# A change to a kernel

A Trainium2 kernel in raw Bass. Each change is traced through the code before it is run; then its result is given, and at the end why.

## The inputs

From the reference program:

~~~python
kernel_name = 'mk_hybrid_d1_jaxref_r8_0edd76'
~~~

The reference program's inputs, by name, type and shape:

~~~text
L0_attn_a_hidden_states: float32 [4, 512, 512]
L0_attn_a_Wqkv: float32 [512, 544]
L0_attn_a_Wo: float32 [512, 512]
L0_attn_b_wq: float32 [512, 4096]
L0_attn_b_wk: float32 [512, 1024]
L0_attn_b_wv: float32 [512, 1024]
L0_attn_b_wo: float32 [4096, 512]
L0_ffn_c1_w: float32 [16, 512]
L0_ffn_c2_w: float32 [1792, 16]
L0_ffn_w1: float32 [1792, 512]
L0_ffn_w2t: float32 [1792, 512]
~~~

## The kernel

This version passes the check below. Parts that the changes do not touch are left out, as marked.

~~~python
from contextlib import ExitStack
import concourse.bass as bass
import numpy as np
from concourse import mybir
F32 = mybir.dt.float32
F32R = mybir.dt.float32r
BF16 = mybir.dt.bfloat16
ALU = mybir.AluOpType
ACT = mybir.ActivationFunctionType
AX = mybir.AxisListType
P = 128
NB, S, D = 4, 512, 512
DT = D // P
# ... lines 14 to 16 left out
INTER, SPARSE, RANK = 1792, 32, 16
IT = INTER // P
CH = 256
NCH = INTER // CH
CBLK = 2 * CH // SPARSE
CROWS = 96
def f32(ap):
    return ap.bitcast(F32)
# ... lines 25 to 30 left out
class Chain:
    def __init__(self, e, sem, before=0):
        self.e, self.sem, self.before, self.n = e, sem, before, 0
    def __call__(self, instruction):
        self.n += 1
        instruction.then_inc(self.sem, 1)
        self.e.wait_ge(self.sem, self.before + self.n)
def ffn(nc, tag, drams, xt, consts, out=None, rank=None):
    c1, c2, w1, w2t = drams
    ident, identb, ones, rev = consts
    with ExitStack() as st:
        sb, ps, sem = sb_in(nc, st), ps_in(nc, st), sem_in(nc)
        with ExitStack() as early:
            w1_raw, w2_raw = (sb_in(nc, early)(f"{tag}{x}_raw", [P, IT, D]) for x in ("w1", "w2"))
        w1l, w2l = (sb(f"{tag}{x}_low", [P, IT, D], F32R) for x in ("w1", "w2"))
        w1h, w2h = (sb(f"{tag}{x}_high", [P, IT, D], F32R) for x in ("w1", "w2"))
        with ExitStack() as early:
            c1_raw = sb_in(nc, early)(f"{tag}c1_raw", [P, DT, CROWS])
        c1l, c1h = (sb(f"{tag}c1_{x}", [P, DT, CROWS], F32R) for x in ("low", "high"))
        c2s = sb(f"{tag}c2_stacked", [CROWS, INTER], F32R)
        zh, zl = (sb(f"{tag}z_{x}", [P, DT, S], F32R) for x in ("high", "low"))
        zf = sb(f"{tag}z", [P, DT, S])
        tmp = [sb(f"{tag}ln_tmp{i}", [P, S]) for i in range(3)]
        ts = sb(f"{tag}t_stacked", [CROWS, S], F32R)
        eq = sb(f"{tag}is_max", [P, CBLK, SPARSE], BF16)
        mx = sb(f"{tag}block_max", [P, CBLK])
        first = sb(f"{tag}first_max", [P, CBLK], BF16)
        mask = sb(f"{tag}mask", [P, 2, ST, CH], BF16)
        mts = sb(f"{tag}mask_turned", [P, 2, 2, S], BF16)
        hm = sb(f"{tag}hidden", [P, S])
        with ExitStack() as early:
            c2_raw = sb_in(nc, early)(f"{tag}c2_raw", [CROWS, INTER])
        hh, hl = (sb(f"{tag}hidden_{x}", [P, 2, S], F32R) for x in ("high", "low"))
        acc = ps(f"{tag}acc", [P, DT, S])
        hp = [ps(f"{tag}hidden_sum{i}", [P, S]) for i in range(2)]
        aux = [ps(f"{tag}aux{i}", [P, S]) for i in range(2)]
        first_squares = [x.bitcast(F32)[:, k * S:(k + 1) * S] for x in
                         (mask[:, :].rearrange("p a t c -> p (a t c)"), mts[:, :].rearrange("p a j t -> p (a j t)"))
                         for k in range(2)]
        c_in, c_high, c_low = (sem(f"{tag}c_{x}") for x in ("landed", "high_ready", "low_ready"))
        w_in = [sem(f"{tag}w_landed{i}") for i in range(NCH)]
# ... lines 72 to 77 stand in the diff
        t_high = sem(f"{tag}t_high_written")
        dve_step, pool_step, act_step = sem(f"{tag}dve_step"), sem(f"{tag}pool_step"), sem(f"{tag}act_step")
        mask_ready = sem(f"{tag}mask_half_ready")
        h_full, h_masked = sem(f"{tag}hidden_sum_full"), sem(f"{tag}hidden_masked")
        hh_ready, hl_ready = sem(f"{tag}hidden_high_ready"), sem(f"{tag}hidden_low_ready")
        h_used, acc_added = sem(f"{tag}hidden_used"), sem(f"{tag}acc_added")
        x_summed, sq_ready, sq_added = sem(f"{tag}x_summed"), sem(f"{tag}square_ready"), sem(f"{tag}square_added")
        y0_ready, z_ready = sem(f"{tag}rsqrt_seed_ready"), sem(f"{tag}z_ready")
        zh_ready, zl_ready = sem(f"{tag}z_high_ready"), sem(f"{tag}z_low_ready")
        order = [("I", 0), ("I", 1)]
        for c in range(NCH):
            order += [("M", c)] + ([("I", 2 * c + 2), ("I", 2 * c + 3)] if c + 1 < NCH else [])
            order += [("mean", 0)] * (c == 1) + [("var", 0)] * (c == 4)
        order += [("T", 0)]
        BEFORE = ["mean", "var", "T"]
        HALF = len(order) // 2
        assert len(order) % 2 == 0
        def use(it, what, i=0):
            uses = order if not last_batch(it) else [x for x in order if x[0] in "IM"]
            n = BEFORE.index(what) if it is None else uses.index((what, i)) + len(BEFORE)
            return n % 2, (0 if it is None else it * HALF) + n // 2 + 1
        def last_batch(it):
            return isinstance(it, int) and it == NB - 1
        def aux_write(e, it, what, i=0):
            k, n = use(it, what, i)
            if not isinstance(n, int) or n > 1:
                e.wait_ge(aux_free[k], n - 1)
            return aux[k], aux_full[k]
        def aux_read(e, it, what, i=0):
# ... lines 107 to 109 left out
        def aux_done(e, it, what, i=0):
# ... lines 111 to 114 left out
        def of_ln(it, per):
            return 0 if it is None else (it + 1) * per
        def batch_after(it):
            return 0 if it is None else it + 1
# ... lines 119 to 125 left out
        def _(e):
            def load_weights(i):
                two = slice(2 * i, 2 * i + 2)
                e.dma_start(w1_raw[:, two], w1[:, two]).then_inc(w_in[i], 16)
                e.dma_start(w2_raw[:, two], w2t[:, two]).then_inc(w_in[i], 16)
            if rank is not None:
                e.dma_start(tmp[2][:, 0:SPARSE], rank).then_inc(rank_in, 16)
            e.dma_start(c1_raw[:, :, :], c1).then_inc(c_in, 16)
            e.dma_start(c2_raw[:, :], c2).then_inc(c_in, 16)
            for i in range(NCH):
                load_weights(i)
            if out is not None:
                for b in range(NB - 1):
                    here = slice(b * S, (b + 1) * S)
                    e.wait_ge(acc_added, b + 1)
                    e.dma_start(out[:, :, here], xt[:, :, here]).then_inc(stored, 16)
                for d in range(DT):
                    e.wait_ge(acc_added, NB + d)
                    e.dma_start(out[:, d, (NB - 1) * S:], xt[:, d, (NB - 1) * S:]).then_inc(stored, 16)
                e.wait_ge(stored, 16 * (NB - 1 + DT))
        @block.tensor
        def _(e):
            def mean(it):
                bank, full = aux_write(e, it, "mean")
                e.wait_ge(x_summed, it + 1)
                e.matmul(bank[:, :], ones[:, :], tmp[2][:, :], start=True, stop=True).then_inc(full, 1)
            def var(it):
                bank, full = aux_write(e, it, "var")
                e.wait_ge(sq_added, it * 3 + 3)
                e.matmul(bank[:, :], ones[:, :], tmp[2][:, :], start=True, stop=True).then_inc(full, 1)
            def first_mean():
                bank, full = aux_write(e, None, "mean")
                for d in range(DT):
                    mm = e.matmul(bank[:, :], ones[:, :], xt[:, d, 0:S], start=d == 0, stop=d == DT - 1)
                mm.then_inc(full, 1)
            def first_var():
                bank, full = aux_write(e, None, "var")
                for d in range(DT):
                    e.wait_ge(first_squared, d + 1)
                    mm = e.matmul(bank[:, :], ones[:, :], first_squares[d], start=d == 0, stop=d == DT - 1)
                mm.then_inc(full, 1)
# ... lines 167 to 179 stand in the diff
                    aux_done(e, it - 1 if not first_batch(it) else None, "T")
                    if first_batch(it):
                        e.wait_ge(c_low, 2)
                for half in halves:
                    bank, full = aux_write(e, it, "I", 2 * c + half)
                    for k in range(2):
                        t = 2 * half + k
                        mm = e.matmul(bank[:, k * CH:(k + 1) * CH], ts[:, t * P:(t + 1) * P],
                                      c2s[:, c * CH:(c + 1) * CH], start=True, stop=True)
                    mm.then_inc(full, 1)
            def turn_masks(it, c):
                e.wait_ge(mask_ready, it * 2 * NCH + 2 * c + 2)
                bank, full = aux_write(e, it, "M", c)
                turned = bank[:, :].bitcast(BF16).rearrange("p (j t) -> p j t", j=2)
                for j in range(2):
                    for t in range(ST):
                        mm = e.transpose(turned[:, j, t * P:(t + 1) * P],
                                         mask[:, c % 2, t, j * P:(j + 1) * P], identb[:, :])
                mm.then_inc(full, 1)
            def up(it, j):
                e.wait_ge(h_masked, it * IT + j + 1)
                if first_batch(it):
                    e.wait_ge(w1_low, j // 2 + 1)
                for d in range(DT):
                    for n, (w, z) in enumerate([(w1h, zh), (w1h, zl), (w1l, zh)]):
                        mm = e.matmul(hp[j % 2][:, :], w[:, j, d * P:(d + 1) * P], z[:, d, :],
# ... lines 206 to 219 left out
            def body(it, first, last):
                router_scores(it, 0)
                for c in range(NCH):
                    up(it, 2 * c)
                    if c == 0:
                        up(it, 1)
                    else:
                        if c == 1:
                            router_scores(it, 1, [1])
                        down(it, 2 * c - 2)
                    turn_masks(it, c)
                    if c + 1 < NCH:
                        router_scores(it, c + 1, [0])
                    if c:
                        up(it, 2 * c + 1)
                        if c + 1 < NCH:
                            router_scores(it, c + 1, [1])
                        down(it, 2 * c - 1)
                    if c == 1 and not last:
                        mean(it)
                    if c == 4 and not last:
                        var(it)
                down(it, IT - 2)
                if not last:
                    router_first(it)
                down(it, IT - 1)
# ... lines 246 to 252 stand in the diff
            def centre(it):
                bank, free = aux_read(e, it, "mean")
                e.tensor_tensor(zf[:, :, :], xt[:, :, bass.ts(batch_after(it), S)],
                                bank[:, :].unsqueeze(1).broadcast_to([P, DT, S]), ALU.subtract).then_inc(free, 1)
            def first_centre():
                bank, free = aux_read(e, None, "mean")
                for d in range(DT):
                    e.tensor_tensor(zf[:, d], xt[:, d, 0:S], bank[:, :], ALU.subtract).then_inc(first_centred, 1)
                e.wait_ge(first_centred, DT)
                e.sem_inc(free, 1)
            def variance(it):
                bank, free = aux_read(e, it, "var")
                e.tensor_scalar(tmp[0][:, :], bank[:, :], LN_EPS, None, ALU.add).then_inc(free, 1)
            def normalise(it, chain):
                e.wait_ge(y0_ready, of_ln(it, 1) + 1)
                chain(e.scalar_tensor_tensor(tmp[2][:, :], tmp[0][:, :], -0.5, tmp[1][:, :], ALU.mult, ALU.mult))
                chain(e.tensor_tensor(tmp[2][:, :], tmp[2][:, :], tmp[1][:, :], ALU.mult))
# ... lines 270 to 275 stand in the diff
                    e.tensor_tensor(zl[:, d], zf[:, d], f32(zh[:, d]), ALU.subtract).then_inc(zl_ready, 1)
            def stack_t(it):
                e.wait_ge(t_high, of_ln(it, 1) + 1)
                bank, free = aux_read(e, it, "T")
                e.tensor_tensor(ts[32:64, :], bank[32:64, :], f32(ts[32:64, :]), ALU.subtract).then_inc(free, 1)
            def find_max(it, c, half, chain):
                bank, free = aux_read(e, it, "I", 2 * c + half)
                scores = bank[:, :].rearrange("p (g k) -> p g k", k=SPARSE)
                chain(e.tensor_reduce(mx[:, :], scores, AX.X, ALU.max))
                e.tensor_tensor(eq[:, :, :], scores, mx[:, :].unsqueeze(2).broadcast_to([P, CBLK, SPARSE]),
                                ALU.is_equal).then_inc(free, 1)
                aux_done(e, it, "I", 2 * c + half)
                chain(e.tensor_tensor(eq[:, :, :], eq[:, :, :],
                                      rev[:, :].unsqueeze(1).broadcast_to([P, CBLK, SPARSE]), ALU.mult))
                chain(e.tensor_reduce(first[:, :], eq[:, :, :], AX.X, ALU.max))
                if c >= 2:
                    k, n = use(it, "M", c - 2)
                    e.wait_ge(aux_full[k], n)
                out = mask[:, c % 2, 2 * half:2 * half + 2, :].rearrange("p t (g k) -> p (t g) k", k=SPARSE)
                e.tensor_tensor(out, eq[:, :, :], first[:, :].unsqueeze(2).broadcast_to([P, CBLK, SPARSE]),
                                ALU.is_equal).then_inc(mask_ready, 1)
            def keep_hidden(it, j):
                aux_done(e, it, "M", j // 2)
                e.wait_ge(h_full, it * IT + j + 1)
                e.wait_ge(hl_ready, it * IT + j)
                e.scalar_tensor_tensor(hm[:, :], hp[j % 2][:, :], 0.0, mts[:, j // 2 % 2, j % 2, :],
                                       ALU.max, ALU.mult).then_inc(h_masked, 1)
            def add_out(it):
                e.wait_ge(h_used, it * IT + IT + 2)
                here = xt[:, :, bass.ts(it, S)]
                e.tensor_tensor(here, here, acc[:, :, :], ALU.add).then_inc(acc_added, 1)
            def body(it, first, last):
                chain = Chain(e, dve_step, it * (3 * 2 * NCH + 3) + 3)
                find_max(it, 0, 0, chain)
                find_max(it, 0, 1, chain)
                if not first:
                    add_out(it - 1)
                for c in range(NCH):
                    if c == 2 and not last:
                        centre(it)
                    if c == 5 and not last:
                        variance(it)
                    for half in range(2):
                        keep_hidden(it, 2 * c + half)
                        if c + 1 < NCH:
                            find_max(it, c + 1, half, chain)
                    if c == 5 and not last:
                        normalise(it, chain)
                if not last:
                    low_z(it)
                    stack_t(it)
            e.sem_inc(h_masked, 2)
            if rank is not None:
# ... lines 329 to 341 stand in the diff
            e.wait_ge(h_used, NB * IT + 2)
            for d in range(DT):
                here = xt[:, d, (NB - 1) * S:]
                e.tensor_tensor(here, here, acc[:, d], ALU.add).then_inc(acc_added, 1)
        @block.scalar
        def _(e):
            def square(it, d):
                if d == 0:
                    aux_done(e, it, "mean")
                if d >= 2:
                    e.wait_ge(sq_added, it * 3 + 1)
                e.activation(tmp[d % 2][:, :], zf[:, d], ACT.Square).then_inc(sq_ready, 1)
            def seed(it):
                k, n = use(it, "var")
                aux_done(e, it, "var")
                e.activation(tmp[1][:, :], tmp[0][:, :], ACT.Ln).then_inc(act_step, 1)
# ... lines 358 to 367 stand in the diff
                e.copy(w1h[:, 2 * i:2 * i + 2], w1_raw[:, 2 * i:2 * i + 2]).then_inc(w1_high, 1)
            def high_w2(i):
                e.wait_ge(w_in[i], 32)
                e.copy(w2h[:, 2 * i:2 * i + 2], w2_raw[:, 2 * i:2 * i + 2]).then_inc(w2_high, 1)
            def high_t(it):
                bank, _ = aux_read(e, it, "T")
                e.copy(ts[:, :], bank[0:CROWS, :]).then_inc(t_high, 1)
            def body(it, first, last):
                for c in range(NCH):
                    e.wait_ge(h_masked, it * IT + max(2 * c, 0))
                    bank, free = aux_read(e, it, "M", c)
                    e.copy(mts[:, c % 2], bank[:, :].bitcast(BF16).rearrange("p (j t) -> p j t", j=2))\
                        .then_inc(free, 1)
                    for j in (2 * c, 2 * c + 1):
                        e.wait_ge(h_masked, it * IT + j + 3)
# ... lines 383 to 389 stand in the diff
                    if c == 2:
                        square(it, 0)
                        square(it, 1)
                    if c == 3:
                        square(it, 2)
                        square(it, 3)
                    if c == 5:
                        seed(it)
# ... lines 398 to 413 stand in the diff
        def _(e):
            def sum_x(it, chain):
                e.wait_ge(z_ready, it + 1)
                if not first_batch(it):
                    e.wait_ge(acc_added, it - 1)
                here = xt[:, :, bass.ts(batch_after(it), S)]
                chain(e.tensor_tensor(tmp[2][:, :], here[:, 0], here[:, 1], ALU.add))
                chain(e.tensor_tensor(tmp[2][:, :], tmp[2][:, :], here[:, 2], ALU.add))
                e.tensor_tensor(tmp[2][:, :], tmp[2][:, :], here[:, 3], ALU.add).then_inc(x_summed, 1)
            def sum_squares(it, n):
                e.wait_ge(sq_ready, it * DT + n + 2)
                if n:
                    e.wait_ge(sq_added, it * 3 + n)
                e.tensor_tensor(tmp[2][:, :], tmp[0][:, :] if n == 0 else tmp[2][:, :], tmp[(n + 1) % 2][:, :],
                                ALU.add).then_inc(sq_added, 1)
            def low_hidden(it, j):
                e.wait_ge(hh_ready, it * IT + j + 1)
                e.tensor_tensor(hl[:, j % 2], hm[:, :], f32(hh[:, j % 2]), ALU.subtract).then_inc(hl_ready, 1)
            def body(it, first, last):
                if not last:
                    sum_x(it, Chain(e, pool_step, it * 2))
                for c in range(NCH):
# ... lines 436 to 442 stand in the diff
                    if c == 3 and not last:
                        sum_squares(it, 1)
                        sum_squares(it, 2)
            def low_w1(i):
                e.wait_ge(w1_high, i + 1)
                e.tensor_tensor(w1l[:, 2 * i:2 * i + 2], w1_raw[:, 2 * i:2 * i + 2], f32(w1h[:, 2 * i:2 * i + 2]), ALU.subtract).then_inc(w1_low, 1)
# ... lines 449 to 455 stand in the diff
PAIRS = AH // 2
HG = AH // 4
KV = 48
VROWS = 80
R_QHI, R_QLO, R_BIAS, R_MAX, R_QHI2, R_ZERO = 0, 16, 32, 38, 40, 56
LAG = 3
def unit_base(qt):
    return HG * qt * (qt + 1) // 2
def causal_attention(nc, drams, x, eye_and_ones, xt, consts, tables):
    ident, identb, ones = consts[:3]
    after, before, q_rows, k_rows = tables
    wqkv, wo = drams
    with ExitStack() as st:
        sb, ps, sem = sb_in(nc, st), ps_in(nc, st), sem_in(nc)
        q_dram = nc.dram_tensor("a_q_stacked", [2, 64, PAIRS, S], F32).ap()
        k_dram = nc.dram_tensor("a_k_stacked", [2, P, S], F32).ap()
        o_dram = nc.dram_tensor("a_out_parts", [NB, 2, AH * AD, S], F32).ap()
        sums_dram, inv_dram = (nc.dram_tensor(f"a_exp_{x}", [NB, AH, S], F32).ap() for x in ("sums", "inverses"))
        wh, wl = (sb(f"a_wq_{x}", [P, DT, AH * AD], F32R) for x in ("high", "low"))
        wkvh, wkvl = (sb(f"a_wkv_{x}", [P, DT, KV], F32R) for x in ("high", "low"))
        woh, wol = (sb(f"a_wo_{x}", [P, DT, D], F32R) for x in ("high", "low"))
        ka = [sb(f"a_keys{i}", [P, S], F32R) for i in range(2)]
        kan = [sb(f"a_keys_next{i}", [P, S], F32R) for i in range(2)]
        vs, vn = sb("a_values", [P, ST, VROWS], F32R), sb("a_values_next", [P, ST, VROWS], F32R)
        below, above = sb("a_below_mask", [P, P], BF16), sb("a_above_mask", [P, 4 * P], BF16)
        with ExitStack() as early:
# ... lines 482 to 487 left out
        zh, zl = (sb(f"a_z_{x}", [P, DT, S], F32R) for x in ("high", "low"))
        zf = sb("a_z", [P, DT, S])
        tmp = [sb(f"a_ln_tmp{i}", [P, S]) for i in range(3)]
# ... lines 491 to 496 left out
        at = zf[:, 0:3]
# ... lines 498 to 505 left out
        names = ("max_full", "max_read", "scores_full", "exp_done", "low_by_vector", "low_by_pool", "pv_done", "o_copied",
                 "misc_used", "m_high", "m_low", "kv_high", "kv_low", "vt_copied", "v_high", "v_low", "q_high", "q_low",
                 "k_landed", "keys_kept", "x_summed", "sq_ready", "sq_added", "centred", "seed", "z_ready", "zh_ready", "zl_ready",
                 "pool_step", "act_step", "dve_step", "at_ready", "at_high", "at_low", "wo_added", "out_landed",
# ... lines 510 to 534 left out
        class Batch:
# ... lines 536 to 540 left out
            def misc(self, x):
                if self.it is None:
# ... lines 543 to 545 left out
                full = len(small) // 2
                return n % 2, (0 if self.first else self.it * full) + n // 2 + 1
            def ahead(self):
                return 0 if self.it is None else self.it + 1
# ... lines 550 to 600 left out
        def searched(b, qt):
            return (b.it if b.it is not None and qt < ST else b.ahead()) * sum(GROUPS) + sum(GROUPS[:qt % ST])
        def step_of(b, qt):
            base = -ST if b.it is None else b.it * ST
# ... lines 605 to 607 left out
        def _(e):
# ... lines 609 to 612 left out
            def small_product(b, kind, i, part=None):
                parts = range(DT) if part is None else range(part * DT // 2, (part + 1) * DT // 2)
                k, n = b.misc((kind, i))
                bank, full = misc[k], misc_full[k]
                if part != 1:
                    wait(e, misc_free[k], n - 1)
                if kind in ("mean", "var"):
                    wait(e, s["x_summed"] if kind == "mean" else s["sq_added"],
                         b.ahead() * (1 if kind == "mean" else 3) + (1 if kind == "mean" else 3))
                    mm = e.matmul(bank[:, :], ones[:, :], tmp[2][:, :], start=True, stop=True)
                elif kind in ("KV", "Q"):
                    e.wait_ge(s["zl_ready"], (b.ahead() + 1) * DT)
                    w = (wkvh, wkvl) if kind == "KV" else [x[:, :, i * P:(i + 1) * P] for x in (wh, wl)]
                    out = bank[0:KV, :] if kind == "KV" else bank[:, :]
                    for d in parts:
                        mm = three(out, [x[:, d, :] for x in w], [z[:, d, :] for z in (zh, zl)], d == 0, d == DT - 1)
# ... lines 629 to 642 left out
                if part != 0:
                    mm.then_inc(full, 1)
            def max_scores(b, qt, j):
                t, keys, bank = qt % ST, kan if qt >= ST else ka, mbank[j % 2]
                if j == 0:
                    e.wait_ge(q_landed[t], 16 * (b.ahead() + (1 if qt >= ST else 0)) if b.it is not None else 16)
# ... lines 649 to 674 left out
            def weigh(b, g):
# ... lines 676 to 679 left out
                for x in (ph, pl):
                    mm = e.matmul(obank[hg % 2][0:VROWS, :], vs[:, kt, :], x[:, g % 4, :], start=kt == 0 and x is ph,
                                  stop=kt == qt and x is pl)
# ... lines 683 to 701 left out
        def _(e):
            def read_small(b, kind, i, chain):
# ... lines 704 to 707 left out
                elif kind == "var":
                    e.wait_ge(misc_full[k], n)
                    e.tensor_scalar(tmp[0][:, :], bank[:, :], LN_EPS, None, ALU.add).then_inc(free, 1)
                elif kind == "KV":
                    e.wait_ge(s["kv_high"], b.ahead() + 1)
                    e.scalar_tensor_tensor(kxl[32:KV, :], bank[32:KV, :], AD ** -0.5, f32(kxh[32:KV, :]), ALU.mult,
                                           ALU.subtract).then_inc(s["kv_low"], 1)
                    e.wait_ge(s["kv_low"], b.ahead() + 1)
                    e.sem_inc(free, 1)
                elif kind == "Vt":
                    e.wait_ge(s["v_high"], b.ahead() + 1)
                    e.tensor_tensor(vn[:, :, 32:32 + AD], bank[:, 0:ST * AD].rearrange("p (t d) -> p t d", t=ST),
                                    f32(vn[:, :, 0:AD]), ALU.subtract).then_inc(s["v_low"], 1)
                    e.wait_ge(s["v_low"], b.ahead() + 1)
                    e.sem_inc(free, 1)
                elif kind == "Q":
                    e.wait_ge(s["q_high"], b.ahead() * DT + i + 1)
                    e.tensor_tensor(qsl[:, i % 2], bank[:, :], f32(qsh[:, i % 2]), ALU.subtract).then_inc(s["q_low"], 1)
                    e.wait_ge(s["q_low"], b.ahead() * DT + i + 1)
                    e.sem_inc(free, 1)
                elif kind == "mT":
                    step, par = step_of(b, i)
                    e.wait_ge(s["m_high"], step + 1)
                    e.scalar_tensor_tensor(ml[:, par], bank[0:AH, 0:P], -1.0, f32(mh[:, par]), ALU.mult,
                                           ALU.subtract).then_inc(s["m_low"], 1)
                    e.wait_ge(s["m_low"], step + 1)
                    e.sem_inc(free, 1)
                else:
                    e.wait_ge(misc_full[k], n)
                    here = xt[:, i, bass.ds((b.it - 1) * S, S)]
                    e.tensor_tensor(here, here, bank[:, :], ALU.add).then_inc(free, 1)
            def centre(b, d):
                k, n = b.misc(("mean", 0))
                if d == 0:
                    e.wait_ge(misc_full[k], n)
                    wait(e, s["zl_ready"], b.ahead() * DT)
                    if b.it is not None and not b.first:
                        e.wait_ge(s["at_low"], (b.it - 1) * DT)
                e.tensor_tensor(zf[:, d], xt[:, d, bass.ts(0 if b.it is None else b.it + 1, S)], misc[k][:, :],
                                ALU.subtract).then_inc(s["centred"], 1)
                if d == DT - 1:
                    e.wait_ge(s["centred"], (b.ahead() + 1) * DT)
                    e.sem_inc(misc_free[k], 1)
            def inverse_std(b, chain):
                e.wait_ge(s["seed"], b.ahead() + 1)
                chain(e.scalar_tensor_tensor(tmp[2][:, :], tmp[0][:, :], -0.5, tmp[1][:, :], ALU.mult, ALU.mult))
                chain(e.tensor_tensor(tmp[2][:, :], tmp[2][:, :], tmp[1][:, :], ALU.mult))
                chain(e.scalar_tensor_tensor(tmp[0][:, :], tmp[2][:, :], 1.5, tmp[1][:, :], ALU.add, ALU.mult))
            def normalise(b, d):
                e.tensor_tensor(zf[:, d], zf[:, d], tmp[0][:, :], ALU.mult).then_inc(s["z_ready"], 1)
# ... lines 758 to 771 left out
            def low_probs(b, g):
                e.wait_ge(s["exp_done"], b.it * UB + g + 1)
                e.tensor_tensor(pl[:, g % 4], pf[:, g % 4], f32(ph[:, g % 4]), ALU.subtract)\
                    .then_inc(s["low_by_vector"], 1)
            def low_weights(i):
                raw, hi, lo = splits[i]
                e.wait_ge(s["w_high"], i + 1)
                e.tensor_tensor(lo, raw, f32(hi), ALU.subtract).then_inc(s["w_low"], 1)
# ... lines 780 to 782 left out
            def out_tile(count, chain, at=at, landed=None):
                e.wait_ge(landed or s["out_landed"], 32 * (1 if landed else count + 1))
                chain(e.tensor_tensor(at[:, 0], at[:, 0], at[:, 1], ALU.add))
                e.tensor_tensor(at[:, 0], at[:, 0], at[:, 2], ALU.mult).then_inc(s["at_ready"], 1)
            def low_out(m, count, at=at):
                e.wait_ge(s["at_high"], count + 1)
                e.tensor_tensor(atl[:, m], at[:, 0], f32(ath[:, m]), ALU.subtract).then_inc(s["at_low"], 1)
# ... lines 790 to 796 left out
            def body(b):
                chain = Chain(e, s["dve_step"], 3 if b.first else b.it * 7 - 1)
                keep_keys(b)
                for kind, *x in b.steps():
                    if kind == "max":
                        find_max(b, *x)
                    elif kind == "scores":
                        g = x[0]
                        if not b.last:
# ... lines 806 to 809 left out
                            if VAR + 4 < g <= VAR + 4 + DT:
                                normalise(b, g - VAR - 5)
# ... lines 812 to 824 left out
            chain = Chain(e, s["dve_step"])
# ... lines 826 to 830 left out
            for x in BEFORE:
# ... lines 832 to 839 left out
                for d in range(DT):
                    if x[0] == "mean":
                        centre(first, d)
                    if x[0] == "var":
                        if d == 0:
                            inverse_std(first, chain)
                        normalise(first, d)
# ... lines 847 to 849 left out
            chain = Chain(e, s["dve_step"], 7 * NB - 4)
# ... lines 851 to 858 left out
        def _(e):
            def read_small(b, kind, i):
                k, n = b.misc((kind, i))
                bank = misc[k]
                if kind == "var":
                    e.wait_ge(misc_free[k], n)
                    e.activation(tmp[1][:, :], tmp[0][:, :], ACT.Ln).then_inc(s["act_step"], 1)
                    e.wait_ge(s["act_step"], b.ahead() + 1)
                    e.activation(tmp[1][:, :], tmp[1][:, :], ACT.Exp, scale=-0.5).then_inc(s["seed"], 1)
                elif kind == "KV":
                    e.wait_ge(misc_full[k], n)
                    wait(e, s["k_landed"], 96 * b.ahead())
                    e.copy(vt[:, :], bank[0:AD, :]).then_inc(s["vt_copied"], 1)
                    e.activation(kxh[32:KV, :], bank[32:KV, :], ACT.Copy, scale=AD ** -0.5).then_inc(s["kv_high"], 1)
                elif kind == "Vt":
                    e.wait_ge(misc_full[k], n)
                    wait(e, s["keys_kept"], 3 * b.ahead())
                    e.copy(vn[:, :, 0:AD], bank[:, 0:ST * AD].rearrange("p (t d) -> p t d", t=ST)).then_inc(s["v_high"], 1)
                elif kind == "Q":
                    e.wait_ge(misc_full[k], n)
                    wait(e, q_stored[i % 2], 48 * (DT // 2 * b.ahead() + i // 2))
                    e.copy(qsh[:, i % 2], bank[:, :]).then_inc(s["q_high"], 1)
                elif kind == "mT":
                    step, par = step_of(b, i)
                    e.wait_ge(misc_full[k], n)
                    wait(e, m_landed[par], 64 * (((-1 if b.it is None else b.it) * 2) + i // 2))
                    e.activation(mh[:, par], bank[0:AH, 0:P], ACT.Copy, scale=-1.0).then_inc(s["m_high"], 1)
            def square(b, d):
# ... lines 887 to 889 left out
                e.activation(tmp[d % 2][:, :], zf[:, d], ACT.Square).then_inc(s["sq_ready"], 1)
            def high_z(b, d):
                e.wait_ge(s["z_ready"], b.ahead() * DT + d + 1)
                e.copy(zh[:, d], zf[:, d]).then_inc(s["zh_ready"], 1)
# ... lines 894 to 901 left out
            def copy_out(b, g):
# ... lines 903 to 907 left out
                e.copy(ot[:, hg // 2 % 2, hg % 2], obank[hg % 2][0:VROWS, :].rearrange("p (h q) -> p h q", h=4))\
                    .then_inc(s["o_copied"], 1)
            def high_weights(i):
                raw, hi, _ = splits[i]
                e.wait_ge(s["wo_in" if i == 3 else "w_in"], 16)
                e.copy(hi, raw).then_inc(s["w_high"], 1)
            def high_out(m, count, at=at):
                e.wait_ge(s["at_ready"], count + 1)
                e.copy(ath[:, m], at[:, 0]).then_inc(s["at_high"], 1)
            def body(b):
                for kind, *x in b.steps():
# ... lines 919 to 929 left out
                    elif kind == "pv" and group_end(x[0]) is not None:
# ... lines 931 to 952 left out
        def _(e):
            def sum_x(b, chain):
                wait(e, s["z_ready"], b.ahead() * DT)
                if b.it is None:
# ... lines 957 to 960 left out
                here = xt[:, :, bass.ts(0 if b.it is None else b.it + 1, S)]
                chain(e.tensor_tensor(tmp[2][:, :], here[:, 0], here[:, 1], ALU.add))
                chain(e.tensor_tensor(tmp[2][:, :], tmp[2][:, :], here[:, 2], ALU.add))
                e.tensor_tensor(tmp[2][:, :], tmp[2][:, :], here[:, 3], ALU.add).then_inc(s["x_summed"], 1)
            def sum_squares(b, n):
# ... lines 966 to 968 left out
                e.tensor_tensor(tmp[2][:, :], tmp[0][:, :] if n == 0 else tmp[2][:, :], tmp[(n + 1) % 2][:, :],
                                ALU.add).then_inc(s["sq_added"], 1)
            def low_z(b, d):
                e.wait_ge(s["zh_ready"], b.ahead() * DT + d + 1)
                e.tensor_tensor(zl[:, d], zf[:, d], f32(zh[:, d]), ALU.subtract).then_inc(s["zl_ready"], 1)
            def low_probs(b, g):
                e.wait_ge(s["exp_done"], b.it * UB + g + 1)
                e.tensor_tensor(pl[:, g % 4], pf[:, g % 4], f32(ph[:, g % 4]), ALU.subtract)\
                    .then_inc(s["low_by_pool"], 1)
            def body(b):
                if not b.last:
                    sum_x(b, Chain(e, s["pool_step"], b.it * 2 + 2))
# ... lines 981 to 994 left out
            sum_x(first, Chain(e, s["pool_step"]))
# ... lines 996 to 1003 left out
        def _(e):
# ... lines 1005 to 1067 left out
            def body(b):
                for kind, *x in b.steps():
# ... lines 1070 to 1079 left out
                    if kind == "pv" and group_end(x[0]) is not None and group_end(x[0]) % 2:
# ... lines 1081 to 1106 left out
            for b in range(1, NB):
                here = slice(b * S, (b + 1) * S)
# ... lines 1109 to 1134 left out
def window_attention(nc, drams, xt, consts, tables):
    ident, ones = consts[0], consts[2]
    wq, wk, wv, wo = drams
    with ExitStack() as st:
        sb, ps, sem = sb_in(nc, st), ps_in(nc, st), sem_in(nc)
# ... lines 1140 to 1155 left out
        with ExitStack() as early:
            sbe = sb_in(nc, early)
            zf, sq = sbe("y_centred", [P, 2, DT, S]), sbe("y_squares", [P, DT, S])
            tmp = [[sbe(f"y_tmp{half}_{i}", [P, S]) for i in range(3)] for half in range(2)]
# ... lines 1160 to 1171 left out
        act_step, dve_step = sem("b_act_step"), sem("b_dve_step")
# ... lines 1173 to 1194 left out
        def groups(e, before, body, after=None):
# ... lines 1196 to 1203 left out
        def head(i):
            return slice(i * HD, (i + 1) * HD)
# ... lines 1206 to 1236 left out
        def _(e):
# ... lines 1238 to 1272 left out
            def score(it, n):
# ... lines 1274 to 1278 left out
                for t in range(ST):
                    keys = slice(max(t - 1, 0) * P, (t + 1) * P)
# ... lines 1281 to 1291 left out
            def weigh(it, u):
# ... lines 1293 to 1296 left out
                for k in range(ST):
                    q = slice(k * P, min(k + 2, ST) * P)
                    cols = slice(2 * k * P, min(2 * k + 2, 2 * ST - 1) * P)
# ... lines 1300 to 1346 left out
        def _(e):
            def centre(pair, half):
                e.wait_ge(ln_mean, pair * 2 + half + 1)
                for d in range(DT):
                    e.tensor_tensor(zf[:, half, d], xt[:, d, bass.ts(pair * 2 + half, S)], mean_bank[half],
                                    ALU.subtract).then_inc(ln_centred, 1)
            def normalise_rows(pair, half, chain):
                t = tmp[half]
                e.wait_ge(ln_summed, (pair * 2 + half + 1) * DT)
                e.tensor_scalar(t[0][:, :], var_bank[half], LN_EPS, None, ALU.add).then_inc(ln_vare, 1)
                e.wait_ge(ln_seed, pair * 2 + half + 1)
                chain(e.scalar_tensor_tensor(t[2][:, :], t[0][:, :], -0.5, t[1][:, :], ALU.mult, ALU.mult))
                chain(e.tensor_tensor(t[2][:, :], t[2][:, :], t[1][:, :], ALU.mult))
                chain(e.scalar_tensor_tensor(t[0][:, :], t[2][:, :], 1.5, t[1][:, :], ALU.add, ALU.mult))
                for d in range(DT):
                    e.tensor_tensor(zf[:, half, d], zf[:, half, d], t[0][:, :], ALU.mult).then_inc(ln_z, 1)
                for d in range(DT):
                    e.wait_ge(ln_yh, (pair * 2 + half) * DT + d + 1)
                    e.tensor_tensor(yl[:, d, half * S:(half + 1) * S], zf[:, half, d],
                                    f32(yh[:, d, half * S:(half + 1) * S]), ALU.subtract).then_inc(ln_yl, 1)
            def find_max(it, n):
                e.wait_ge(s_full, it * UNITS + n + 1)
                e.memset(nothing[:, :], 0.0)
                for t in range(ST):
                    k = slice(P if t == 0 else 0, 2 * P)
                    e.tensor_tensor_reduce(probs[:, n % 2, t, k], scores[:, t, k], mask[:, k], 1.0, BELOW_ALL,
                                           ALU.add, ALU.max, top[:, n % 2, t:t + 1]).then_inc(s_max, 1)
                e.wait_ge(s_max, (it * UNITS + n + 1) * ST)
                e.tensor_scalar(bias[:, n % 2], top[:, n % 2], -SM_SCALE, None, ALU.mult).then_inc(bias_ready, 1)
            def normalise(it, n, chain):
                e.wait_ge(exp_done, (it * UNITS + n + 1) * ST)
                chain(e.reciprocal(share[:, n % 2], total[:, n % 2]))
                for t in range(ST):
                    part = probs[:, n % 2, t, (P if t == 0 else 0):]
                    last = e.tensor_scalar(part, part, share[:, n % 2, t:t + 1], None, ALU.mult)
                last.then_inc(p_ready, 1)
            def rope(it, kind, n):
# ... lines 1384 to 1387 left out
                e.tensor_tensor(ra[:, slot], ring[k][:, :], cos[:, :], ALU.mult)
                e.tensor_tensor(rb[0:HALF, slot], ring[k][HALF:, :], sin[HALF:, :], ALU.mult)
                e.tensor_tensor(rb[HALF:, slot], ring[k][0:HALF, :], sin[0:HALF, :], ALU.mult).then_inc(ring_free[k], 1)
            def low_values(it, n):
# ... lines 1392 to 1394 left out
                e.tensor_tensor(vl[:, n % 2], bank, f32(vh[:, n % 2]), ALU.subtract).then_inc(v_low, 1)
                e.wait_ge(v_low, it * 2 + n + 1)
                e.sem_inc(ring_free[k], 1)
            def low_probs(it, u):
                e.wait_ge(pt_high, it * UNITS + u + 1)
                e.tensor_tensor(ptl[:, :], pt[:, 0:(2 * ST - 1) * P], f32(pth[:, :]), ALU.subtract).then_inc(pt_low, 1)
            def low_out(it, u):
                e.wait_ge(o_high, it * UNITS + u + 1)
                slot = u // GRP, u % GRP
                e.tensor_tensor(ol[:, slot[0], slot[1]], obank[:, :], f32(oh[:, slot[0], slot[1]]), ALU.subtract)\
                    .then_inc(o_low, 1)
            def add_out(pair, it, u):
# ... lines 1407 to 1409 left out
                e.tensor_tensor(here, here, wbank[:, :], ALU.add).then_inc(w_free, 1)
            def before(pair):
                for half in range(2):
                    centre(pair, half)
                for half in range(2):
                    normalise_rows(pair, half, Chain(e, dve_step, pair * (6 + KVH * UNITS) + 3 * half))
# ... lines 1416 to 1423 left out
                normalise(it, UNITS, Chain(e, dve_step, pair * (6 + KVH * UNITS) + 6))
            def body(pair, g, it, first, last):
                chain = Chain(e, dve_step, pair * (6 + KVH * UNITS) + 7 + g * UNITS)
                for u in range(UNITS):
# ... lines 1428 to 1439 left out
                    if more:
                        normalise(it, u + 1, chain)
# ... lines 1442 to 1450 left out
        def _(e):
            def square(pair, half):
                for d in range(DT):
# ... lines 1454 to 1457 left out
                    e.activation(sq[:, d], zf[:, half, d], ACT.Square).then_inc(ln_squared, 1)
            def seed_and_high(pair, half):
                t = tmp[half]
# ... lines 1461 to 1465 left out
                for d in range(DT):
                    e.wait_ge(ln_z, b * DT + d + 1)
                    e.copy(yh[:, d, half * S:(half + 1) * S], zf[:, half, d]).then_inc(ln_yh, 1)
# ... lines 1469 to 1474 left out
            def high_rope(it, kind, n):
# ... lines 1476 to 1478 left out
                e.copy(to, ra[:, slot]).then_inc(rope_high, 1)
            def keep_values(it, n):
                k, count = bank_of(it, "V", n)
                e.wait_ge(ring_full[k], count)
                e.copy(vt[:, :], ring[k][:, :]).then_inc(vt_ready, 1)
                e.wait_ge(vt_ready, it * 2 + n + 1)
                e.sem_inc(ring_free[k], 1)
            def high_values(it, n):
                k, count = bank_of(it, "N", n)
                e.wait_ge(ring_full[k], count)
                e.copy(vh[:, n % 2], ring[k][:, :].rearrange("p (t d) -> p t d", t=ST)).then_inc(v_high, 1)
            def split_wkv(it):
                e.wait_ge(raw_in["wkv"], 32 * it + 32)
                e.copy(wkvh[:, :], wkv_raw[:, :]).then_inc(w_high["wkv"], 1)
            def split_wq(it, i):
                if i % 2 == 0:
                    e.wait_ge(raw_in["wq"], 32 * it + 8 * i + 16)
                e.copy(wqh[:, :, head(i)], wq_raw[:, :, head(i % 2)]).then_inc(w_high["wq"], 1)
            def split_wo(it, d, first):
# ... lines 1498 to 1501 left out
                cols = slice(d * P, (d + 1) * P)
                e.copy(woh[:, :, cols], wo_raw[:, :, cols]).then_inc(w_high["wo"], 1)
# ... lines 1504 to 1522 left out
            def body(pair, g, it, first, last):
                for u in range(UNITS):
                    e.wait_ge(pt_full, it * UNITS + u + 1)
                    e.copy(pth[:, :], pt[:, 0:(2 * ST - 1) * P]).then_inc(pt_high, 1)
# ... lines 1527 to 1543 left out
                    e.copy(oh[:, u // GRP, u % GRP], obank[:, :]).then_inc(o_high, 1)
# ... lines 1545 to 1551 left out
        def _(e):
            def rope(it, kind, n):
# ... lines 1554 to 1556 left out
                e.tensor_tensor(ra[:, slot], ra[:, slot], rb[:, slot], ALU.add).then_inc(roped, 1)
                e.wait_ge(rope_high, r)
                hi, lo = [x[:, n % 2] for x in ((qh, ql) if kind == "Q" else (kh, kl))]
                e.tensor_tensor(lo, ra[:, slot], f32(hi), ALU.subtract).then_inc(rope_low, 1)
            def split(name, it, lo, raw, hi):
                e.wait_ge(w_high[name], it + 1)
                e.tensor_tensor(lo, raw, f32(hi), ALU.subtract).then_inc(w_low[name], 1)
# ... lines 1564 to 1572 left out
            def body(pair, g, it, first, last):
                for u in range(UNITS):
# ... lines 1575 to 1577 left out
                    if u < DT:
                        cols = slice(u * P, (u + 1) * P)
# ... lines 1580 to 1584 left out
            e.sem_inc(rope_low, 2)
# ... lines 1586 to 1605 left out
def constants():
# ... lines 1607 to 1613 left out
    after = np.where(k > q, -1.0e30, 0.0).astype(np.float32)
    q_rows, k_rows = alibi_rows()
    return {"q_rows": q_rows, "k_rows": k_rows, "after": after, "before": np.tile(after.T, (1, 4)),
            "cos": np.concatenate([cos, cos]), "sin": np.concatenate([sin, -sin]), "window": window, "eye": eye,
            "ones": np.full((P, P), 1.0 / D, np.float32), "rank": np.ascontiguousarray(rank)}
def by_feature(x):
    return x.reshape(-1, DT, P).transpose(2, 1, 0)
def laid_out(inputs):
    a = {n: np.asarray(inputs[n]) for n in _INS}
    c1 = np.zeros((P, DT, CROWS), np.float32)
    c2 = np.zeros((CROWS, INTER), np.float32)
    for row in range(0, CROWS, 32):
        c1[:, :, row:row + RANK] = by_feature(a["L0_ffn_c1_w"])
        c2[row:row + RANK] = a["L0_ffn_c2_w"].T
# ... lines 1628 to 1665 left out
~~~

## The check

Each version is built for the chip and then run in the instruction-level simulator with its race detector on. The run must end, and the outputs must be finite and agree with the reference within bounds. A version can fail by a data race, a semaphore race, a deadlock, NaN or inf, wrong values, a read of memory that it has not written, or a refusal by the build. The simulator fills memory that was never written with NaN and refuses most reads of bytes that still belong to an earlier tile. The race detector takes semaphore waits and drains, with what follows from them, as order. Queue order serves between TensorE's matmuls and transposes, except in the row-tile case below; on another engine it does not order a compute instruction's write after an earlier compute instruction's read, whatever the distance. It also counts as data races, when nothing orders them, two engines on one PSUM bank and 32-partition quadrant, reads included; two matmuls from different row tiles of one tiling mode into one bank and quadrant; and two Pool instructions in which different Q7 cores both read or both write the same 16 partitions, the cores being counted from each operand's start partition. A wait on an engine's compute instruction covers its earlier compute instructions. Most reads of SBUF or PSUM bytes last written under another tensor's name are refused, padding included.

## Change 1, to the kernel above

~~~diff
--- before.py
+++ after.py
@@ -72,6 +72,7 @@
         w1_high, w1_low = (sem(f"{tag}w1_{x}_ready") for x in ("high", "low"))
         w2_high, w2_low = (sem(f"{tag}w2_{x}_ready") for x in ("high", "low"))
         first_centred, first_squared = sem(f"{tag}first_centred"), sem(f"{tag}first_squared")
+        first_z = sem(f"{tag}first_z_ready")
         stored, rank_in = sem(f"{tag}stored"), sem(f"{tag}rank_landed")
         aux_full = [sem(f"{tag}aux_full{i}") for i in range(2)]
         aux_free = [sem(f"{tag}aux_free{i}") for i in range(2)]
@@ -167,13 +168,21 @@
             def router_first(it):
                 e.wait_ge(zh_ready, of_ln(it, DT) + DT)
                 e.wait_ge(zl_ready, of_ln(it, DT) + DT)
-                if it is None:
-                    e.wait_ge(c_low, 1)
                 bank, full = aux_write(e, it, "T")
                 for n, (w, z) in enumerate([(c1h, zh), (c1h, zl), (c1l, zh)]):
                     for d in range(DT):
                         mm = e.matmul(bank[0:CROWS, :], w[:, d, :], z[:, d, :],
                                       start=n == 0 and d == 0, stop=n == 2 and d == DT - 1)
+                mm.then_inc(full, 1)
+            def first_router():
+                bank, full = aux_write(e, None, "T")
+                e.wait_ge(c_low, 1)
+                for d in range(DT):
+                    e.wait_ge(zh_ready, d + 1)
+                    e.matmul(bank[0:CROWS, :], c1h[:, d, :], zh[:, d, :], start=d == 0, stop=False)
+                    e.matmul(bank[0:CROWS, :], c1l[:, d, :], zh[:, d, :], start=False, stop=False)
+                    e.wait_ge(zl_ready, d + 1)
+                    mm = e.matmul(bank[0:CROWS, :], c1h[:, d, :], zl[:, d, :], start=False, stop=d == DT - 1)
                 mm.then_inc(full, 1)
             def router_scores(it, c, halves=(0, 1)):
                 if c == 0:
@@ -246,7 +255,7 @@
             e.sem_inc(h_used, 2)
             first_mean()
             first_var()
-            router_first(None)
+            first_router()
             loop(e, body)
         @block.vector
         def _(e):
@@ -270,6 +279,15 @@
                 chain(e.scalar_tensor_tensor(tmp[0][:, :], tmp[2][:, :], 1.5, tmp[1][:, :], ALU.add, ALU.mult))
                 e.tensor_tensor(zf[:, :, :], zf[:, :, :], tmp[0][:, :].unsqueeze(1).broadcast_to([P, DT, S]),
                                 ALU.mult).then_inc(z_ready, 1)
+            def first_normalise(chain):
+                e.wait_ge(y0_ready, 1)
+                chain(e.scalar_tensor_tensor(tmp[2][:, :], tmp[0][:, :], -0.5, tmp[1][:, :], ALU.mult, ALU.mult))
+                chain(e.tensor_tensor(tmp[2][:, :], tmp[2][:, :], tmp[1][:, :], ALU.mult))
+                chain(e.scalar_tensor_tensor(tmp[0][:, :], tmp[2][:, :], 1.5, tmp[1][:, :], ALU.add, ALU.mult))
+                for d in range(DT):
+                    e.tensor_tensor(zf[:, d], zf[:, d], tmp[0][:, :], ALU.mult).then_inc(first_z, 1)
+                e.wait_ge(first_z, DT)
+                e.sem_inc(z_ready, 1)
             def low_z(it):
                 for d in range(DT):
                     e.wait_ge(zh_ready, of_ln(it, DT) + d + 1)
@@ -329,13 +347,8 @@
                 e.wait_ge(rank_in, 16)
                 e.tensor_copy(rev[:, :], tmp[2][:, 0:SPARSE])
             first_centre()
-            e.wait_ge(c_high, 1)
-            e.tensor_tensor(c1l[:, :, :], c1_raw[:, :, :], f32(c1h[:, :, :]), ALU.subtract).then_inc(c_low, 1)
             variance(None)
-            e.wait_ge(c_high, 2)
-            rest = slice(64, CROWS)
-            e.tensor_tensor(c2s[rest, :], c2_raw[rest, :], f32(c2s[rest, :]), ALU.subtract).then_inc(c_low, 1)
-            normalise(None, Chain(e, dve_step))
+            first_normalise(Chain(e, dve_step))
             low_z(None)
             stack_t(None)
             loop(e, body)
@@ -358,10 +371,12 @@
                 e.wait_ge(act_step, of_ln(it, 1) + 1)
                 e.activation(tmp[1][:, :], tmp[1][:, :], ACT.Exp, scale=-0.5).then_inc(y0_ready, 1)
             def high_z(it):
-                e.wait_ge(z_ready, of_ln(it, 1) + 1)
                 if it is not None:
+                    e.wait_ge(z_ready, of_ln(it, 1) + 1)
                     e.wait_ge(h_full, it * IT + IT)
                 for d in range(DT):
+                    if it is None:
+                        e.wait_ge(first_z, d + 1)
                     e.copy(zh[:, d], zf[:, d]).then_inc(zh_ready, 1)
             def high_w1(i):
                 e.wait_ge(w_in[i], 32)
@@ -383,7 +398,8 @@
                         e.wait_ge(h_used, it * IT + j + 1)
                         e.copy(hh[:, j % 2], hm[:, :]).then_inc(hh_ready, 1)
                     if first and c + 1 < NCH:
-                        high_w1(c + 1)
+                        if c + 2 < NCH:
+                            high_w1(c + 2)
                         high_w2(c + 1)
                     if last:
                         continue
@@ -398,16 +414,17 @@
                 if not last:
                     high_z(it)
                     high_t(it)
-            e.wait_ge(c_in, 32)
-            e.copy(c1h[:, :, :], c1_raw[:, :, :]).then_inc(c_high, 1)
             for d in range(DT):
                 e.wait_ge(first_centred, d + 1)
                 e.activation(first_squares[d], zf[:, d], ACT.Square).then_inc(first_squared, 1)
+            e.wait_ge(c_in, 32)
+            e.copy(c1h[:, :, :], c1_raw[:, :, :]).then_inc(c_high, 1)
             e.copy(c2s[:, :], c2_raw[:, :]).then_inc(c_high, 1)
             seed(None)
             high_w1(0)
             high_z(None)
             high_t(None)
+            high_w1(1)
             high_w2(0)
             loop(e, body)
         @block.gpsimd
@@ -436,7 +453,8 @@
                     low_hidden(it, 2 * c)
                     low_hidden(it, 2 * c + 1)
                     if first and c + 1 < NCH:
-                        low_w1(c + 1)
+                        if c + 2 < NCH:
+                            low_w1(c + 2)
                         low_w2(c + 1)
                     if c == 2 and not last:
                         sum_squares(it, 0)
@@ -449,7 +467,15 @@
             def low_w2(i):
                 e.wait_ge(w2_high, i + 1)
                 e.tensor_tensor(w2l[:, 2 * i:2 * i + 2], w2_raw[:, 2 * i:2 * i + 2], f32(w2h[:, 2 * i:2 * i + 2]), ALU.subtract).then_inc(w2_low, 1)
+            e.wait_ge(c_high, 1)
+            e.tensor_tensor(c1l[:, :, :], c1_raw[:, :, :], f32(c1h[:, :, :]), ALU.subtract).then_inc(c_low, 1)
+            e.wait_ge(c_high, 2)
+            e.wait_ge(c_low, 1)
+            rest = slice(64, CROWS)
+            e.tensor_tensor(c2s[rest, :], c2_raw[rest, :], f32(c2s[rest, :]), ALU.subtract).then_inc(c_low, 1)
+            e.wait_ge(c_low, 2)
             low_w1(0)
+            low_w1(1)
             low_w2(0)
             loop(e, body)
 AH, AD = 32, 16
~~~

### Trace

1. The diff in order.
 - Adds semaphore `first_z`.
 - PE: `router_first` loses its `c_low` wait. New `first_router` fills aux bank "T" from `c1h`, `c1l`, `zh`, `zl`, waiting per `d`.
 - PE prologue calls `first_router`.
 - Vector: new `first_normalise` writes `zf[:, d]` in four pieces on `first_z`, then `sem_inc(z_ready)`.
 - Vector prologue drops both `c_high` waits and the two subtractions into `c1l` and `c2s`.
 - ACT: `high_z(None)` waits on `first_z`. The `high_w1` calls run one chunk earlier. The `c1h` copy moves behind the squares.
 - Pool: `low_w1` runs one chunk earlier, and the `c1l` and `c2s` subtractions arrive in the prologue.

2. Bank and count of `first_router`. `use(None, "T")` gives n = 2, so bank 0, count 2. `aux_write` waits `aux_free[0]` >= 1. "mean" is n = 0, bank 0, count 1, and `first_centre` frees it with `e.sem_inc(free, 1)` behind `e.wait_ge(first_centred, DT)`. The Vector reads of bank 0 are therefore over before the first matmul. "var" sits in bank 1. The twelve matmuls have `start` only at d = 0 on the first one and `stop` only on the last `zl` one. No other matmul enters bank 0 between them, since the PE code between is only waits. The Trainium skill (PSUM) says the first matmul clears the bits over the bank and written quadrants, and later ones add. The output is `bank[0:CROWS]` every time, so the same three quadrants are covered.

3. Do the operands exist when read? `c1h`: ACT copy, `c_high` 1; Pool waits `c_high` 1 and its subtraction raises `c_low` to 1; PE waits `c_low` 1. That covers `c1h` transitively and `c1l` directly. `zh[:, d]`: `zh_ready` d+1 from ACT in order. `zl[:, d]`: `zl_ready` d+1 from `low_z(None)`, where `of_ln(None, DT)` is 0. At d = 0 this needs 1 and 1; at d = 2, 3 and 3; at d = 3, 4 and 4. The sum holds the same twelve products in another order, differing at fp32 rounding only. A near tie in the block maximum could flip in batch 0, but the old order had rounding of the same size.

4. `first_normalise`. `wait_ge(y0_ready, 1)` follows ACT's second seed activation, which comes after the four Squares on ACT, so the Square reads of `zf` are covered before Vector overwrites `zf`. `tmp[2]` was read by the `rev` copy on Vector, and its first write here needs more than queue order. The path is: `variance(None)` completes after that copy and raises `aux_free`, `seed` does `aux_done(e, it, "var")`, then `y0_ready`. A wait on an engine's compute instruction covers its earlier compute instructions, so losing the `c_high` waits leaves this closed. The three chained writes bring `dve_step` to 3, matching `it * (3 * 2 * NCH + 3) + 3` at it = 0. `tmp[0]` is waited for before the four multiplies.

5. `z_ready`. It must reach 1 once, before `sum_x(0)`, which waits for 1 and writes `tmp[2]`. The wait `first_z` >= 4 precedes the sequencer-only `sem_inc`. The skill's PSUM page warns that a trailing increment does not signal completion, but the wait on engine-attached increments supplies it. The next increment comes from `normalise(0)` later on Vector, giving 2, which `high_z(0)` expects as 1 + 1.

6. `high_z(None)`: waits `first_z` 1, 2, 3, 4 and copies piece d. Vector's increments come in order from a single engine. Vector never rewrites `zf` before `centre(0)`, in a later stage behind `zh_ready` 4 in `low_z`. Is `zf` read safely by `low_z` on Vector? `wait_ge(first_z, DT)` precedes it. Closed.

7. Raw buffers share addresses with later ones. `c1_raw` and `c1l` follow the closed `early` stack with the same shape, so the subtraction is in place; its other reader, the ACT copy, is done at `c_high` 1. `c2_raw` is 1792*4 = 7168 bytes and lies under `hh` (4096) and the first 3072 bytes of `hl`. Now Pool is the last reader of `c2_raw`. Could ACT write `hh` early? ACT's `hh` copy waits `h_masked` >= j + 3, so 3 at j = 0, with 2 given by `sem_inc`; the third comes from `keep_hidden(0, 0)`, after `find_max(0, 0, ..)`, which needs scores from PE, which waits `c_low` 2 in `router_scores(it, 0)`. `c_low` 2 is the increment on Pool's reading instruction. `hl` is written by Pool itself, and Pool executed `e.wait_ge(c_low, 2)`. Both closed. The reads carry the name `c2_raw`, last written by DMA under that name, with `c_in` 32 covering both DMAs.

8. Pool operands starting at 64. In `c2s[rest]`, core 0 takes 64..79 and core 1 takes 80..95, while a start-0 instruction gives those to cores 4 and 5. That could race with neighbours on Pool. Before it stands `wait_ge(c_low, 1)`, behind it `wait_ge(c_low, 2)`, and both neighbours are thereby separated. All operands are in SBUF and span 32 partitions from 64; F32R output on Pool already occurs in `low_w1`. `c2s[rest]` was written by ACT at `c_high` 2, which Pool waits for. PE reads all 96 rows behind `c_low` 2, which transitively covers rows 0..63.

9. Semaphore `c_low`: both increments are Pool's, the second issued after waiting for the first, so PE's wait for 1 can only be met first by the `c1l` subtraction.

10. Weights. ACT `high_w1`: 0, 1 in the prologue, then c+2 for c = 0..4 gives 2..6; c = 5 gives only `high_w2(6)`; c = 6 none. Pool: `low_w1` 0, 1, then 2..6, with waits `w1_high` i+1 from 1 to 7. `low_w2` 0, then 1..6. Every chunk appears once and in rising order on both engines. `w1l` overlays `w1_raw` with equal shape; chunk i is overwritten only after `w1_high` i+1, and DMA chunk i after `w_in[i]` 32. `up(0, 2)` needs `w1_low` 2, now supplied in the prologue. Other chunks' bytes are disjoint.

11. Is there a cycle in the prologue? PE mean, Vector centre, ACT squares, PE var, Vector variance. ACT then waits only for DMAs before `seed`, then Vector normalises, ACT copies `zh`, Vector makes `zl`, and PE multiplies with Pool's `c_low` 1, which depends on ACT's copy before `seed`. `high_t` then waits for PE's full bank, which needs no weights. After it ACT runs `high_w1(1)` and `high_w2(0)`, and Pool's `low_w1(1)` and `low_w2(0)` wait on those alone. Only afterwards does Pool enter `sum_x`. Sync's loads wait on nothing. No ring appears.

12. Body waits: Pool at c = 0 runs `low_w1(2)` after `low_hidden(0, 0)` and `(0, 1)`; ACT runs `high_w1(2)` after the two `hh` copies those need. At c = 4, chunk 6 is ready well before `up(0, 12)`. No wait points forward.

13. One more semaphore per call of `ffn`. `sem_in` is left out, so whether semaphores are recycled does not show; the printed declarations give about 40 in `ffn`, short of the 256 on the core, of which some are reserved. No SBUF or PSUM tensor is added.

14. No fault was found. The riskiest new access is Pool's read of `c2_raw[64:96]`, both for the core split and for `hh` and `hl` beneath; `e.wait_ge(c_low, 1)`, `e.wait_ge(c_low, 2)` and the PE wait for `c_low` 2 close it. The residual risk is a rounding-level mask flip or a left-out line. The forecast is that the version passes.

Verdict before the run: it passes the check (chance of passing: 88 in 100).

### Result

The version passed the check.

## Why change 1 passed

A near version failed with a data race:

~~~text
RaceCondition: Serialization hazard (Pool instruction with Q7 core 4 reading SBUF partitions 64-79 then Pool instruction with Q7 core 0 reading SBUF partitions 64-79): the earlier instruction is Pool instruction #290 and engine Pool is only synchronized with Pool instructions through #289 when the current instruction issues; two Q7 cores both reading, or both writing, the same 16 SBUF partitions at the same time can corrupt data and hang the Pool engine (seen on trn2 hardware). Make the Pool engine wait for the earlier instruction's completion before it issues the current one.
Earlier instruction:
[cut]
~~~

From that version to this one:

~~~diff
--- before.py
+++ after.py
@@ -471,6 +471,8 @@
             e.tensor_tensor(c1l[:, :, :], c1_raw[:, :, :], f32(c1h[:, :, :]), ALU.subtract).then_inc(c_low, 1)
             e.wait_ge(c_high, 2)
+            e.wait_ge(c_low, 1)
             rest = slice(64, CROWS)
             e.tensor_tensor(c2s[rest, :], c2_raw[rest, :], f32(c2s[rest, :]), ALU.subtract).then_inc(c_low, 1)
+            e.wait_ge(c_low, 2)
             low_w1(0)
             low_w1(1)
~~~

The place most likely to break is the work moved to Pool. `c1l[:, :, :]` starts at partition 0, so core 4 handles partitions 64-79 there. `c2_raw[rest, :]` starts at 64, so core 0 handles those same partitions. Pool issue order does not hold the eight cores together, as the Trainium skill (GPSIMD engine) states. The message gives the deciding rule: two cores both reading, or both writing, the same 16 partitions need a wait.

The near version lacks both `c_low` waits. Its message gives core 4 then core 0, both reading 64-79, which is likely the `c1l` subtraction followed by the `c2s` one. `e.wait_ge(c_high, 2)` does not help, because it waits on ACT's copy and not on Pool. `e.wait_ge(c_low, 1)` waits for the first subtraction's own increment. `e.wait_ge(c_low, 2)` guards the reverse pair, `c2s` then the start-0 `low_w1(0)`. A version lacking only that wait was not run.

Before the change Vector did both subtractions, so no Q7 cores were involved. The late read of `c2_raw`, which lies under `hh` and `hl`, is safe too: PE's `e.wait_ge(c_low, 2)` precedes the scores that lead to the first `hh` write.

On a chip. No chip run of this version is shown, and a pass in the simulator leaves that open.

The trace in hindsight. The forecast was right. Step 8 decided it: cores 0 and 1 for `c2s[rest]`, cores 4 and 5 for a start-0 operand, and both waits named as the separation. The near version's message confirms that core split for the first pair. The pass settles two open doubts in the simulator: the reordered router sum in step 3 stays within bounds, and the semaphore count in step 13, which rested on the left-out `sem_in`, is accepted.

To carry over. When work moves to Pool with an operand that starts at a nonzero partition, map the cores of it and of the Pool instructions before and after, and look for a wait on Pool's own completion or an explicit drain of Pool at both boundaries; a wait on another engine's work that does not itself follow Pool's completion is not one.
